# A change to a kernel

A Trainium2 kernel in Tile for eight cores. Each change is traced through the code before it is run; then its result is given, and at the end why.

## The inputs

From the reference program:

~~~python
kernel_name = 'mk_prb_d1_jaxref_r4_e6b66f'
~~~

The reference program's inputs, by name, type and shape, before any split over the cores:

~~~text
L0_attn_x: bfloat16 [1, 4096, 512]
L0_attn_W_attn: bfloat16 [1536, 512]
L0_attn_W_proj: bfloat16 [512, 512]
L0_attn_w_std: bfloat16 [16]
L0_attn_w_rec: bfloat16 [16]
L0_ffn_gate_w: bfloat16 [512, 1536]
L0_ffn_up_w: bfloat16 [512, 1536]
L0_ffn_down_w: bfloat16 [1536, 512]
L0_ffn_gate_scale: bfloat16 [1536]
L0_ffn_up_scale: bfloat16 [1536]
L0_ffn_down_scale: bfloat16 [512]
~~~

## The kernel

This version passes the check below.

~~~python
import concourse.tile as tile
import concourse.bass as bass
from concourse import mybir
from concourse.masks import make_identity
from concourse.kernels.custom_comms.mesh import tile_mesh_allgather_device, tile_mesh_alltoall_device
FP = mybir.dt.float32
BF = mybir.dt.bfloat16
U16 = mybir.dt.uint16
U32 = mybir.dt.uint32
BUD = 1.0
ALU = mybir.AluOpType
AF = mybir.ActivationFunctionType
RG = [list(range(8))]
def input_shard_spec():
    ax = ("core_a", "core_b", "hbm")
    return {
        "L0_attn_w_std": (ax,),
        "L0_attn_w_rec": (ax,),
        "L0_ffn_gate_w": (("core_a", "core_b"), "hbm"),
        "L0_ffn_up_w": (("core_a", "core_b"), "hbm"),
        "L0_ffn_down_w": (("core_a", "core_b"), "hbm"),
    }
def kernel(tc, ins, outs):
    nc = tc.nc
    P = 128
    F = 256
    x2 = ins["L0_attn_x"][0]
    Wa = ins["L0_attn_W_attn"]
    Wp = ins["L0_attn_W_proj"]
    out2 = outs[0][0]
    pid = nc.partition_id()
    NCH, NS = 8, 4
    SC = 1.0 / (32.0 ** 0.5)
    ET = mybir.EngineType
    with tc.sbuf_pool(name="const", bufs=1) as cp, \
         tc.sbuf_pool(name="work", bufs=3) as wp, \
         tc.sbuf_pool(name="pp", bufs=7) as ppool, \
         tc.psum_pool(name="psc", bufs=3) as psc, \
         tc.psum_pool(name="pso", bufs=1) as pso, \
         tc.psum_pool(name="psm", bufs=1) as psm, \
         tc.manual_schedule(engines={ET.PE, ET.Activation, ET.DVE, ET.Pool, ET.SP}):
        xv = x2.rearrange("(t p) c -> p t c", p=P)
        xst = {}
        def load_x(j):
            xst[j] = wp.tile([P, 4, 512], BF, name="xs", bufs=4)
            if j == 0:
                for i in range(4):
                    nc.sync.dma_start(out=xst[0][:, i, :], in_=xv[:, i, :])
            else:
                nc.sync.dma_start(out=xst[j][:], in_=xv[:, 4 * j:4 * j + 4, :])
        wraw = cp.tile([P, 512], BF, name="wraw")
        wvraw = cp.tile([64, 512], BF, name="wvraw")
        wsr = cp.tile([P, 2, 2], BF, name="wsr")
        load_x(0)
        nc.scalar.dma_start(out=wsr[:, 0, :], in_=ins["L0_attn_w_std"][:].partition_broadcast(P))
        nc.scalar.dma_start(out=wsr[:, 1, :], in_=ins["L0_attn_w_rec"][:].partition_broadcast(P))
        nc.gpsimd.dma_start(out=wraw[0:48, :], in_=Wa[bass.ds(pid * 48, 48), :])
        nc.gpsimd.dma_start(out=wraw[48:96, :], in_=Wa[bass.ds(pid * 48 + 384, 48), :])
        nc.gpsimd.dma_start(out=wraw[96:112, :], in_=Wa[bass.ds(pid * 16 + 1280, 16), :])
        nc.gpsimd.dma_start(out=wraw[112:128, :], in_=Wa[bass.ds(pid * 16 + 1408, 16), :])
        nc.gpsimd.dma_start(out=wvraw[:, :], in_=Wa[bass.ds(pid * 64 + 768, 64), :])
        load_x(1)
        load_x(2)
        fraw = cp.tile([P, 3, 768], BF, name="fraw")
        nc.sync.dma_start(out=fraw[:, 0, :], in_=ins["L0_ffn_gate_w"][:])
        nc.sync.dma_start(out=fraw[:, 1, :], in_=ins["L0_ffn_up_w"][:])
        nc.sync.dma_start(out=fraw[:, 2, :].rearrange("p (k i) -> p k i", k=3), in_=ins["L0_ffn_down_w"][:].rearrange("(k p) i -> p k i", p=P))
        load_x(3)
        ident = cp.tile([P, P], BF, name="ident")
        make_identity(nc, ident[:])
        mask = cp.tile([P, P], BF, name="mask")
        nc.gpsimd.memset(mask[:], 1.0)
        nc.gpsimd.affine_select(out=mask[:], in_=mask[:], pattern=[[1, P]], compare_op=ALU.is_ge, fill=0.0, base=0, channel_multiplier=-1)
        shiftt = cp.tile([P, 1], FP, name="shiftt")
        nc.gpsimd.memset(shiftt[:], -60.0)
        wpr = cp.tile([P, 4, 512], BF, name="wpr")
        nc.sync.dma_start(out=wpr[:], in_=Wp[:].rearrange("(k p) c -> p k c", p=P))
        gsr = cp.tile([P, 2, 12], BF, name="gsr")
        nc.sync.dma_start(out=gsr[:, 0, :], in_=ins["L0_ffn_gate_scale"][:].rearrange("(b p) -> p b", p=P))
        nc.sync.dma_start(out=gsr[:, 1, :], in_=ins["L0_ffn_up_scale"][:].rearrange("(b p) -> p b", p=P))
        dsb = cp.tile([P, 512], BF, name="dsb")
        nc.sync.dma_start(out=dsb[:], in_=ins["L0_ffn_down_scale"][:].partition_broadcast(P))
        xres = cp.tile([P, NS, 512], BF, name="xres")
        xrv = x2.rearrange("(s r p) c -> p s r c", p=P, r=8)
        for s in range(NS):
            nc.gpsimd.dma_start(out=xres[:, s, :], in_=xrv[:, s, bass.ds(pid, 1), :].rearrange("p o c -> p (o c)"))
        mt2 = psm.tile([P, 2, F], FP, name="mt2")
        mcnt = [0]
        def mslot():
            mcnt[0] += 1
            return mt2[:, mcnt[0] % 2, :]
        def mslot_bf(n=P):
            return mslot().bitcast(BF).rearrange("p (k t) -> p k t", k=4)[:, :, 0:n]
        def rsqrt(y, v, n):
            t = wp.tile([P, 8], FP, name="nt")[:, 0:n]
            nc.vector.tensor_scalar(t.bitcast(U32), v.bitcast(U32), 1, None, op0=ALU.logical_shift_right)
            nc.vector.tensor_scalar(y.bitcast(U32), t.bitcast(U32), -1, 0x5f3759df, op0=ALU.mult, op1=ALU.add)
            for _ in range(3):
                nc.vector.tensor_tensor(t, y, y, op=ALU.mult)
                nc.vector.scalar_tensor_tensor(t, t, -0.5, v, op0=ALU.mult, op1=ALU.mult)
                nc.vector.scalar_tensor_tensor(y, t, 1.5, y, op0=ALU.add, op1=ALU.mult)
        xnS = [cp.tile([P, 4, 1024], BF, name=f"xnS{s}") for s in range(NS)]
        xnT = [xnS[j // 2][:, :, (j % 2) * 512:(j % 2) * 512 + 512] for j in range(NCH)]
        QT = [cp.tile([P, 512], BF, name=f"QT{j}") for j in range(NCH)]
        KT = [cp.tile([P, 256], BF, name=f"KT{j}") for j in range(NCH)]
        Vx = [cp.tile([P, 4, 2, 33], BF, name=f"Vx{j}") for j in range(NCH)]
        for j in range(NCH):
            nc.gpsimd.memset(Vx[j][:, :, :, 32:33], 1.0)
        aall = [cp.tile([P, 8, 64], BF, name=f"aall{s}") for s in range(NS)]
        wT = cp.tile([P, 4, 2, 2, 32], BF, name="wT")
        wvT = cp.tile([P, 4, 64], BF, name="wvT")
        wpT = cp.tile([P, 4, 512], BF, name="wpT")
        def ln_chunk(j):
            stats = wp.tile([P, 4, 6], FP, name="stats")
            mv = wp.tile([P, 4, 2], FP, name="mv")
            var = wp.tile([P, 4], FP, name="var")
            rstd = wp.tile([P, 4], FP, name="rstd")
            nmr = wp.tile([P, 4], FP, name="nmr")
            for i in range(4):
                nc.vector.bn_stats(out=stats[:, i, :], in_=xst[j][:, i, :])
                nc.vector.bn_aggr(out=mv[:, i, :], in_=stats[:, i, :])
            nc.vector.tensor_scalar(var[:], mv[:, :, 1], 1e-5, None, op0=ALU.add)
            rsqrt(rstd[:], var[:], 4)
            nc.vector.scalar_tensor_tensor(nmr[:], mv[:, :, 0], -1.0, rstd[:], op0=ALU.mult, op1=ALU.mult)
            for i in range(4):
                xn = wp.tile([P, 512], BF, name="xn", bufs=8)
                eng = nc.vector if j < 2 else nc.gpsimd
                eng.tensor_scalar(xn[:], xst[j][:, i, :], rstd[:, i:i + 1], nmr[:, i:i + 1], op0=ALU.mult, op1=ALU.add)
                yield xn
            if j + 4 < NCH:
                load_x(j + 4)
        def head_scalars():
            wsf = cp.tile([P, 4], FP, name="wsf")
            rs = cp.tile([P, 4], FP, name="rs")
            um = cp.tile([P, 2], FP, name="um")
            ca = cp.tile([P, 2], FP, name="ca")
            cb = cp.tile([P, 2], FP, name="cb")
            sq = cp.tile([P, 4], FP, name="sq")
            wsr2 = wsr[:].rearrange("p a b -> p (a b)")
            nc.vector.tensor_scalar(wsf[:], wsr2, 1e-8, None, op0=ALU.max)
            rsqrt(rs[:], wsf[:], 4)
            nc.vector.tensor_tensor(sq[:], rs[:], wsf[:], op=ALU.mult)
            nc.vector.tensor_scalar(um[:], wsr[:, 1, :], 0.1, None, op0=ALU.is_gt)
            nc.vector.tensor_tensor(cb[:], um[:], sq[:, 2:4], op=ALU.mult)
            nc.vector.tensor_scalar(um[:], um[:], -1.0, 1.0, op0=ALU.mult, op1=ALU.add)
            nc.vector.tensor_tensor(ca[:], um[:], sq[:, 0:2], op=ALU.mult)
            return sq, ca, cb
        def prep_w(sq, ca, cb):
            ptw = mslot_bf()
            for k in range(4):
                nc.tensor.transpose(ptw[:, k, :], wraw[:, k * P:(k + 1) * P], ident[:])
            lowt = cp.tile([P, 4, 4, 8], FP, name="lowt")
            for q in range(2):
                for h in range(2):
                    nc.vector.tensor_scalar(wT[:, :, q, h, 0:24], ptw[:, :, q * 48 + h * 24:q * 48 + h * 24 + 24], sq[:, h:h + 1], None, op0=ALU.mult)
                    own = ptw[:, :, 96 + q * 16 + h * 8:96 + q * 16 + h * 8 + 8]
                    oth = ptw[:, :, 96 + (1 - q) * 16 + h * 8:96 + (1 - q) * 16 + h * 8 + 8]
                    nc.vector.tensor_scalar(lowt[:, :, 2 * q + h, :], own, ca[:, h:h + 1], None, op0=ALU.mult)
                    nc.vector.scalar_tensor_tensor(wT[:, :, q, h, 24:32], oth, cb[:, h:h + 1], lowt[:, :, 2 * q + h, :], op0=ALU.mult, op1=ALU.add)
            ptv = mslot_bf(64)
            for k in range(4):
                nc.tensor.transpose(ptv[:, k, :], wvraw[:, k * P:(k + 1) * P], ident[0:64, 0:64])
            nc.vector.tensor_copy(wvT[:], ptv)
        def prep_chunk(j, lns):
            for i in range(4):
                xn = lns[i]
                pt = mslot_bf()
                for k in range(4):
                    nc.tensor.transpose(pt[:, k, :], xn[:, k * P:(k + 1) * P], ident[:])
                if j < 2:
                    nc.scalar.copy(xnT[j][:, :, i * P:(i + 1) * P], pt)
                else:
                    nc.vector.tensor_copy(xnT[j][:, :, i * P:(i + 1) * P], pt)
                yield 0.3
            if j + 1 < NCH:
                lnq[j + 1] = list(ln_chunk(j + 1))
            for hf in range(2):
                c0 = hf * F
                pq = mslot()
                for k in range(4):
                    nc.tensor.matmul(pq, lhsT=wT[:, k].rearrange("p a b c -> p (a b c)"), rhs=xnT[j][:, k, c0:c0 + F], start=(k == 0), stop=(k == 3))
                nc.vector.tensor_copy(QT[j][0:64, c0:c0 + F], pq[0:64, :])
                for par in range(2):
                    nc.vector.tensor_copy(KT[j][64 * par:64 * par + 64, hf * P:(hf + 1) * P], pq[64:128, par * P:(par + 1) * P])
                if j < 1:
                    nc.vector.tensor_copy(QT[j][64:128, c0:c0 + F], QT[j][0:64, c0:c0 + F])
                else:
                    nc.gpsimd.tensor_copy(QT[j][64:128, c0:c0 + F], QT[j][0:64, c0:c0 + F])
                yield 0.53
            pv = mslot().rearrange("p (i d) -> p i d", i=4)
            for i in range(4):
                for k in range(4):
                    nc.tensor.matmul(pv[:, i, :], lhsT=xnT[j][:, k, i * P:(i + 1) * P], rhs=wvT[:, k, :], start=(k == 0), stop=(k == 3))
                if i % 2 == 0:
                    yield 0.27
            nc.vector.tensor_copy(Vx[j][:, :, :, 0:32], pv.rearrange("p i (h d) -> p i h d", h=2))
            yield 0.27
        fe = wp.tile([P, 3 * 768], BF, name="fe", tag="yall", bufs=1)
        fall_ = cp.tile([P, 8, 3 * 768], BF, name="fall")
        fall = fall_[:]
        def quant():
            fr = fraw[:].rearrange("p a b -> p (a b)")
            nc.vector.tensor_scalar(fe[:].bitcast(U16), fr.bitcast(U16), 0x7F80, None, op0=ALU.bitwise_and)
            nc.vector.tensor_scalar(fe[:], fe[:], 2.0 ** -6, 24.0, op0=ALU.max, op1=ALU.mult)
            nc.vector.tensor_tensor(fr, fr, fe[:], op=ALU.add)
            nc.vector.tensor_tensor(fr, fr, fe[:], op=ALU.subtract)
            tile_mesh_allgather_device(tc, fall, fr, "R p f -> S p R f", replica_groups=RG)
            yield 0.0
        base = [cp.tile([P, 512], FP, name=f"base{s}") for s in range(NS)]
        hT = [cp.tile([P, 12, F], BF, name=f"hT{u}") for u in range(2)]
        xo = [cp.tile([P, 4, F], BF, name=f"xo{u}") for u in range(2)]
        def ffn():
            gsf = cp.tile([P, 12], FP, name="gsf")
            usf = cp.tile([P, 12], FP, name="usf")
            nc.vector.tensor_copy(gsf[:], gsr[:, 0, :])
            nc.vector.tensor_scalar(usf[:], gsr[:, 1, :], 0.5, None, op0=ALU.mult)
            def wblk(which, k, b):
                a = which * 768 + (b % 6) * P
                return fall[:, 2 * k + b // 6, a:a + P]
            def up(u, g, w):
                for b in range(4 * g, 4 * g + 4):
                    pu = mslot()
                    for k in range(4):
                        nc.tensor.matmul(pu, lhsT=wblk(1, k, b), rhs=xo[u][:, k, :], start=(k == 0), stop=(k == 3))
                    nc.vector.scalar_tensor_tensor(hT[u][:, b, :], pu, usf[:, b:b + 1], w[:, b % 4, :], op0=ALU.mult, op1=ALU.mult)
                    yield 0.53
            prev = None
            for u in range(2):
                for s2 in range(2):
                    s = 2 * u + s2
                    xsv = xnS[s][:].rearrange("p k (r t) -> p k r t", r=8)
                    nc.vector.tensor_copy(xo[u][:, :, s2 * P:(s2 + 1) * P], xsv[:, :, bass.ds(pid, 1), :].rearrange("p k o t -> p k (o t)"))
                for g in range(3):
                    gb = wp.tile([P, 4, F], BF, name="gb", bufs=2)
                    th = wp.tile([P, 4, F], BF, name="th", bufs=2)
                    w = wp.tile([P, 4, F], BF, name="w", bufs=2)
                    for b in range(4 * g, 4 * g + 4):
                        pg = mslot()
                        for k in range(4):
                            nc.tensor.matmul(pg, lhsT=wblk(0, k, b), rhs=xo[u][:, k, :], start=(k == 0), stop=(k == 3))
                        nc.vector.tensor_scalar(gb[:, b % 4, :], pg, gsf[:, b:b + 1], None, op0=ALU.mult)
                        yield 0.53
                    nc.scalar.activation(th[:], gb[:], AF.Tanh, scale=0.5)
                    nc.gpsimd.tensor_scalar(th[:], th[:], 1.0, None, op0=ALU.add)
                    nc.gpsimd.tensor_tensor(w[:], th[:], gb[:], op=ALU.mult)
                    if prev is not None:
                        yield from up(*prev)
                    prev = (u, g, w)
            yield from up(*prev)
            for s in range(NS):
                u, s2 = s // 2, s % 2
                for hf in range(2):
                    pd = mslot()
                    for b in range(12):
                        nc.tensor.matmul(pd, lhsT=hT[u][:, b, s2 * P:(s2 + 1) * P], rhs=fall[:, 2 * (b // 3) + hf, 1536 + (b % 3) * F:1536 + (b % 3) * F + F], start=(b == 0), stop=(b == 11))
                        if b % 4 == 3 and b < 11:
                            yield 0.53
                    nc.vector.tensor_tensor(base[s][:, hf * F:(hf + 1) * F], pd, dsb[:, hf * F:(hf + 1) * F], op=ALU.mult)
                    yield 0.53
                nc.gpsimd.tensor_tensor(base[s][:], base[s][:], xres[:, s, :], op=ALU.add)
        def prep_proj():
            for o in range(4):
                pt = mslot_bf()
                for k in range(4):
                    nc.tensor.transpose(pt[:, k, :], wpr[:, o, k * P:(k + 1) * P], ident[:])
                nc.vector.tensor_copy(wpT[:, :, o * P:(o + 1) * P], pt)
                yield 0.3
        ars = {}
        def exchange(s):
            ars[s] = cp.tile([P, 8, 64], BF, name=f"ar{s}")
            tile_mesh_alltoall_device(tc, ars[s][:], aall[s][:], replica_groups=RG)
        def finish(s):
            arf = ars[s][:].rearrange("p r f -> p (r f)")
            pt = mslot_bf()
            for k in range(4):
                nc.tensor.transpose(pt[:, k, :], arf[:, k * P:(k + 1) * P], ident[:])
            aT = wp.tile([P, 4, P], BF, name="aT")
            nc.vector.tensor_copy(aT[:], pt)
            yield 0.3
            y = wp.tile([P, 512], BF, name="y")
            for hf in range(2):
                pj = mslot()
                for k in range(4):
                    nc.tensor.matmul(pj, lhsT=aT[:, k, :], rhs=wpT[:, k, hf * F:(hf + 1) * F], start=(k == 0), stop=(k == 3))
                nc.vector.tensor_tensor(y[:, hf * F:(hf + 1) * F], pj, base[s][:, hf * F:(hf + 1) * F], op=ALU.add)
                yield 0.53
            yall = wp.tile([P, 8, 512], BF, name="yall", tag="yall", bufs=1)
            tile_mesh_allgather_device(tc, yall[:], y[:], "R p f -> S p R f", replica_groups=RG)
            nc.sync.dma_start(out=out2[1024 * s:1024 * (s + 1), :].rearrange("(r p) c -> p r c", p=P), in_=yall[:])
        bursts = [(j, m) for j in range(NCH) for m in range(2 * j + 2)]
        pss, pts, pos = {}, {}, {}
        def geom(j, kt):
            off = max(kt - 4 * j, 0) * P
            return off, 512 - off
        def scores(b):
            j, m = b
            pss[b] = [psc.tile([P, 2, 512], FP, name="ps") for _ in range(2)]
            for par in range(2):
                kt = 2 * m + par
                off, n = geom(j, kt)
                jj = kt // 4
                c = ((kt % 4) // 2) * P
                for h in range(2):
                    r = 64 * par + 32 * h
                    nc.tensor.matmul(pss[b][par][:, h, 0:n], lhsT=KT[jj][r:r + 32, c:c + P], rhs=QT[j][r:r + 32, off:512], start=True, stop=True)
        def exps(b):
            j, m = b
            pts[b] = []
            for par in range(2):
                kt = 2 * m + par
                off, n = geom(j, kt)
                p = ppool.tile([P, 2, 512], BF, name="pt")
                nc.scalar.activation(p[:, :, 0:n], pss[b][par][:, :, 0:n], AF.Exp, scale=SC, bias=shiftt[:])
                if kt >= 4 * j:
                    nc.vector.tensor_tensor(p[:, :, 0:P], p[:, :, 0:P], mask[:].rearrange("p (o f) -> p o f", o=1).broadcast_to([P, 2, P]), op=ALU.mult)
                pts[b].append(p)
        def av(b):
            j, m = b
            if m == 0:
                pos[j] = pso.tile([P, 4, 2, 33], FP, name="po")
            po = pos[j]
            for par in range(2):
                kt = 2 * m + par
                off, n = geom(j, kt)
                for qb in range(off // P, 4):
                    for h in range(2):
                        nc.tensor.matmul(po[:, qb, h, :], lhsT=pts[b][par][:, h, qb * P - off:(qb + 1) * P - off], rhs=Vx[kt // 4][:, kt % 4, h, :], start=(kt == 0 and qb == 0 and h == 0), stop=(kt == 4 * j + qb), skip_group_check=True)
            if m == 2 * j + 1:
                rl = wp.tile([P, 4, 2, 1], FP, name="rl")
                nc.vector.reciprocal(rl[:], po[:, :, :, 32:33])
                nc.vector.tensor_tensor(aall[j // 2][:, 4 * (j % 2):4 * (j % 2) + 4, :].rearrange("p q (h d) -> p q h d", h=2), po[:, :, :, 0:32], rl[:].broadcast_to([P, 4, 2, 32]), op=ALU.mult)
        from collections import deque
        queue = deque()
        done = set()
        def run(budget=None, until=None):
            t = 0.0
            while queue:
                if until is not None and until in done:
                    return
                if budget is not None and t >= budget:
                    return
                name, g = queue[0]
                try:
                    t += next(g)
                except StopIteration:
                    done.add(name)
                    queue.popleft()
        def add(name, g):
            queue.append((name, g))
        lnq = {}
        lnq[0] = list(ln_chunk(0))
        sc3 = head_scalars()
        prep_w(*sc3)
        for j in range(NCH):
            def pj_(j=j):
                yield from prep_chunk(j, lnq[j])
            add(("prep", j), pj_())
            if j == 1:
                add("quant", quant())
            if j == 4:
                add("proj", prep_proj())
        add("ffn", ffn())
        run(until=("prep", 0))
        scores(bursts[0])
        prevb = None
        nb = len(bursts)
        for i, b in enumerate(bursts):
            exps(b)
            if i + 1 < nb:
                nj = bursts[i + 1][0]
                if nj != b[0]:
                    run(until=("prep", nj))
                scores(bursts[i + 1])
            if prevb is not None:
                av(prevb)
            prevb = b
            run(budget=BUD)
        av(prevb)
        run()
        for s in range(NS):
            exchange(s)
            add(("fin", s), finish(s))
        run()
~~~

## The check

Each version is built for the chip and then run in the instruction-level simulator with its race detector on. The run must end, and the outputs must be finite and agree with the reference within bounds. A version can fail by a data race, a semaphore race, a deadlock, NaN or inf, wrong values, a read of memory that it has not written, or a refusal by the build. The simulator fills memory that was never written with NaN and refuses most reads of bytes that still belong to an earlier tile. Tile gives a tile its slot at its first write; tiles of one tag take their slots in the order in which the code first writes them, while other ready work may be reordered; a deadlock over slots is found when the kernel is built.

## Change 1, to the kernel above

~~~diff
--- before.py
+++ after.py
@@ -39,6 +39,8 @@
          tc.psum_pool(name="pso", bufs=1) as pso, \
          tc.psum_pool(name="psm", bufs=1) as psm, \
          tc.manual_schedule(engines={ET.PE, ET.Activation, ET.DVE, ET.Pool, ET.SP}):
+        ident = cp.tile([P, P], BF, name="ident")
+        make_identity(nc, ident[:])
         xv = x2.rearrange("(t p) c -> p t c", p=P)
         xst = {}
         def load_x(j):
@@ -49,16 +51,25 @@
             else:
                 nc.sync.dma_start(out=xst[j][:], in_=xv[:, 4 * j:4 * j + 4, :])
         wraw = cp.tile([P, 512], BF, name="wraw")
+        wsw = cp.tile([P, 512], BF, name="wsw")
         wvraw = cp.tile([64, 512], BF, name="wvraw")
-        wsr = cp.tile([P, 2, 2], BF, name="wsr")
+        wsr = cp.tile([P, 2], BF, name="wsr")
+        nc.vector.memset(wsr[:], 1.0)
         load_x(0)
-        nc.scalar.dma_start(out=wsr[:, 0, :], in_=ins["L0_attn_w_std"][:].partition_broadcast(P))
-        nc.scalar.dma_start(out=wsr[:, 1, :], in_=ins["L0_attn_w_rec"][:].partition_broadcast(P))
-        nc.gpsimd.dma_start(out=wraw[0:48, :], in_=Wa[bass.ds(pid * 48, 48), :])
-        nc.gpsimd.dma_start(out=wraw[48:96, :], in_=Wa[bass.ds(pid * 48 + 384, 48), :])
-        nc.gpsimd.dma_start(out=wraw[96:112, :], in_=Wa[bass.ds(pid * 16 + 1280, 16), :])
-        nc.gpsimd.dma_start(out=wraw[112:128, :], in_=Wa[bass.ds(pid * 16 + 1408, 16), :])
-        nc.gpsimd.dma_start(out=wvraw[:, :], in_=Wa[bass.ds(pid * 64 + 768, 64), :])
+        wsv, wrv = ins["L0_attn_w_std"][:], ins["L0_attn_w_rec"][:]
+        for lo, n in ((0, 24), (48, 24), (96, 8), (112, 8)):
+            for h in range(2):
+                nc.sync.dma_start(out=wsr[lo + h * n:lo + h * n + n, 0:1], in_=wsv[h:h + 1].partition_broadcast(n))
+        for lo in (96, 112):
+            for h in range(2):
+                nc.sync.dma_start(out=wsr[lo + h * 8:lo + h * 8 + 8, 1:2], in_=wrv[h:h + 1].partition_broadcast(8))
+        nc.scalar.dma_start(out=wraw[0:48, :], in_=Wa[bass.ds(pid * 48, 48), :])
+        nc.scalar.dma_start(out=wraw[48:96, :], in_=Wa[bass.ds(pid * 48 + 384, 48), :])
+        nc.scalar.dma_start(out=wraw[96:112, :], in_=Wa[bass.ds(pid * 16 + 1280, 16), :])
+        nc.scalar.dma_start(out=wraw[112:128, :], in_=Wa[bass.ds(pid * 16 + 1408, 16), :])
+        nc.scalar.dma_start(out=wsw[112:128, :], in_=Wa[bass.ds(pid * 16 + 1280, 16), :])
+        nc.scalar.dma_start(out=wsw[96:112, :], in_=Wa[bass.ds(pid * 16 + 1408, 16), :])
+        nc.scalar.dma_start(out=wvraw[:, :], in_=Wa[bass.ds(pid * 64 + 768, 64), :])
         load_x(1)
         load_x(2)
         fraw = cp.tile([P, 3, 768], BF, name="fraw")
@@ -66,8 +77,6 @@
         nc.sync.dma_start(out=fraw[:, 1, :], in_=ins["L0_ffn_up_w"][:])
         nc.sync.dma_start(out=fraw[:, 2, :].rearrange("p (k i) -> p k i", k=3), in_=ins["L0_ffn_down_w"][:].rearrange("(k p) i -> p k i", p=P))
         load_x(3)
-        ident = cp.tile([P, P], BF, name="ident")
-        make_identity(nc, ident[:])
         mask = cp.tile([P, P], BF, name="mask")
         nc.gpsimd.memset(mask[:], 1.0)
         nc.gpsimd.affine_select(out=mask[:], in_=mask[:], pattern=[[1, P]], compare_op=ALU.is_ge, fill=0.0, base=0, channel_multiplier=-1)
@@ -84,18 +93,15 @@
         xrv = x2.rearrange("(s r p) c -> p s r c", p=P, r=8)
         for s in range(NS):
             nc.gpsimd.dma_start(out=xres[:, s, :], in_=xrv[:, s, bass.ds(pid, 1), :].rearrange("p o c -> p (o c)"))
-        mt2 = psm.tile([P, 2, F], FP, name="mt2")
-        mcnt = [0]
         def mslot():
-            mcnt[0] += 1
-            return mt2[:, mcnt[0] % 2, :]
-        def mslot_bf(n=P):
+            return psm.tile([P, 512], FP, name="m", tag="m")[:]
+        def mslot_bf(n):
             return mslot().bitcast(BF).rearrange("p (k t) -> p k t", k=4)[:, :, 0:n]
         def rsqrt(y, v, n):
             t = wp.tile([P, 8], FP, name="nt")[:, 0:n]
             nc.vector.tensor_scalar(t.bitcast(U32), v.bitcast(U32), 1, None, op0=ALU.logical_shift_right)
             nc.vector.tensor_scalar(y.bitcast(U32), t.bitcast(U32), -1, 0x5f3759df, op0=ALU.mult, op1=ALU.add)
-            for _ in range(3):
+            for _ in range(2):
                 nc.vector.tensor_tensor(t, y, y, op=ALU.mult)
                 nc.vector.scalar_tensor_tensor(t, t, -0.5, v, op0=ALU.mult, op1=ALU.mult)
                 nc.vector.scalar_tensor_tensor(y, t, 1.5, y, op0=ALU.add, op1=ALU.mult)
@@ -110,91 +116,96 @@
         wT = cp.tile([P, 4, 2, 2, 32], BF, name="wT")
         wvT = cp.tile([P, 4, 64], BF, name="wvT")
         wpT = cp.tile([P, 4, 512], BF, name="wpT")
-        def ln_chunk(j):
+        def ln_chunk(j, extra=False):
             stats = wp.tile([P, 4, 6], FP, name="stats")
             mv = wp.tile([P, 4, 2], FP, name="mv")
-            var = wp.tile([P, 4], FP, name="var")
-            rstd = wp.tile([P, 4], FP, name="rstd")
+            var = wp.tile([P, 6], FP, name="var")
+            rstd = wp.tile([P, 6], FP, name="rstd")
             nmr = wp.tile([P, 4], FP, name="nmr")
+            n = 6 if extra else 4
+            if extra:
+                nc.vector.tensor_scalar(var[:, 4:6], wsr[:], 1e-8, None, op0=ALU.max)
             for i in range(4):
                 nc.vector.bn_stats(out=stats[:, i, :], in_=xst[j][:, i, :])
+            for i in range(4):
                 nc.vector.bn_aggr(out=mv[:, i, :], in_=stats[:, i, :])
-            nc.vector.tensor_scalar(var[:], mv[:, :, 1], 1e-5, None, op0=ALU.add)
-            rsqrt(rstd[:], var[:], 4)
-            nc.vector.scalar_tensor_tensor(nmr[:], mv[:, :, 0], -1.0, rstd[:], op0=ALU.mult, op1=ALU.mult)
+            nc.vector.tensor_scalar(var[:, 0:4], mv[:, :, 1], 1e-5, None, op0=ALU.add)
+            rsqrt(rstd[:, 0:n], var[:, 0:n], n)
+            nc.vector.scalar_tensor_tensor(nmr[:], mv[:, :, 0], -1.0, rstd[:, 0:4], op0=ALU.mult, op1=ALU.mult)
+            xns = []
             for i in range(4):
                 xn = wp.tile([P, 512], BF, name="xn", bufs=8)
-                eng = nc.vector if j < 2 else nc.gpsimd
+                eng = nc.vector if j < 3 else nc.gpsimd
                 eng.tensor_scalar(xn[:], xst[j][:, i, :], rstd[:, i:i + 1], nmr[:, i:i + 1], op0=ALU.mult, op1=ALU.add)
-                yield xn
+                xns.append(xn)
+            if extra:
+                scale_w(var, rstd)
             if j + 4 < NCH:
                 load_x(j + 4)
-        def head_scalars():
-            wsf = cp.tile([P, 4], FP, name="wsf")
-            rs = cp.tile([P, 4], FP, name="rs")
+            return xns
+        rowc = cp.tile([P, 2], FP, name="rowc")
+        def scale_w(var, rstd):
             um = cp.tile([P, 2], FP, name="um")
-            ca = cp.tile([P, 2], FP, name="ca")
-            cb = cp.tile([P, 2], FP, name="cb")
-            sq = cp.tile([P, 4], FP, name="sq")
-            wsr2 = wsr[:].rearrange("p a b -> p (a b)")
-            nc.vector.tensor_scalar(wsf[:], wsr2, 1e-8, None, op0=ALU.max)
-            rsqrt(rs[:], wsf[:], 4)
-            nc.vector.tensor_tensor(sq[:], rs[:], wsf[:], op=ALU.mult)
-            nc.vector.tensor_scalar(um[:], wsr[:, 1, :], 0.1, None, op0=ALU.is_gt)
-            nc.vector.tensor_tensor(cb[:], um[:], sq[:, 2:4], op=ALU.mult)
-            nc.vector.tensor_scalar(um[:], um[:], -1.0, 1.0, op0=ALU.mult, op1=ALU.add)
-            nc.vector.tensor_tensor(ca[:], um[:], sq[:, 0:2], op=ALU.mult)
-            return sq, ca, cb
-        def prep_w(sq, ca, cb):
-            ptw = mslot_bf()
+            nc.vector.tensor_tensor(rowc[:], var[:, 4:6], rstd[:, 4:6], op=ALU.mult)
+            nc.vector.tensor_scalar(um[96:128, 0:1], wsr[96:128, 1:2], 0.1, None, op0=ALU.is_le)
+            nc.vector.tensor_scalar(um[96:128, 1:2], wsr[96:128, 1:2], 0.1, None, op0=ALU.is_gt)
+            nc.vector.tensor_tensor(rowc[96:128, :], rowc[96:128, :], um[96:128, :], op=ALU.mult)
+            nc.vector.tensor_scalar(wraw[:], wraw[:], rowc[:, 0:1], None, op0=ALU.mult)
+            nc.vector.scalar_tensor_tensor(wraw[96:128, :], wsw[96:128, :], rowc[96:128, 1:2], wraw[96:128, :], op0=ALU.mult, op1=ALU.add)
+        def ring(n=1):
+            t = psc.tile([P, 2, 512], FP, name="ps")
+            return t[:, 0, :], t[:, 1, :]
+        def prep_w():
+            b0, b1 = ring()
+            ptw = b0.bitcast(BF).rearrange("p (k t) -> p k t", k=4)[:, :, 0:P]
+            ptv = b1.bitcast(BF).rearrange("p (k t) -> p k t", k=4)[:, :, 0:64]
+            for k in range(4):
+                nc.tensor.transpose(ptv[:, k, :], wvraw[:, k * P:(k + 1) * P], ident[0:64, 0:64])
             for k in range(4):
                 nc.tensor.transpose(ptw[:, k, :], wraw[:, k * P:(k + 1) * P], ident[:])
-            lowt = cp.tile([P, 4, 4, 8], FP, name="lowt")
-            for q in range(2):
-                for h in range(2):
-                    nc.vector.tensor_scalar(wT[:, :, q, h, 0:24], ptw[:, :, q * 48 + h * 24:q * 48 + h * 24 + 24], sq[:, h:h + 1], None, op0=ALU.mult)
-                    own = ptw[:, :, 96 + q * 16 + h * 8:96 + q * 16 + h * 8 + 8]
-                    oth = ptw[:, :, 96 + (1 - q) * 16 + h * 8:96 + (1 - q) * 16 + h * 8 + 8]
-                    nc.vector.tensor_scalar(lowt[:, :, 2 * q + h, :], own, ca[:, h:h + 1], None, op0=ALU.mult)
-                    nc.vector.scalar_tensor_tensor(wT[:, :, q, h, 24:32], oth, cb[:, h:h + 1], lowt[:, :, 2 * q + h, :], op0=ALU.mult, op1=ALU.add)
-            ptv = mslot_bf(64)
-            for k in range(4):
-                nc.tensor.transpose(ptv[:, k, :], wvraw[:, k * P:(k + 1) * P], ident[0:64, 0:64])
-            nc.vector.tensor_copy(wvT[:], ptv)
+            wTv = wT[:].rearrange("p k q h d -> p k (q h) d")
+            nc.scalar.copy(wTv[:, :, :, 0:24], ptw[:, :, 0:96].rearrange("p k (q d) -> p k q d", q=4))
+            nc.scalar.copy(wTv[:, :, :, 24:32], ptw[:, :, 96:128].rearrange("p k (q d) -> p k q d", q=4))
+            nc.scalar.copy(wvT[:], ptv)
+        EARLY = 3
         def prep_chunk(j, lns):
-            for i in range(4):
-                xn = lns[i]
-                pt = mslot_bf()
-                for k in range(4):
-                    nc.tensor.transpose(pt[:, k, :], xn[:, k * P:(k + 1) * P], ident[:])
-                if j < 2:
-                    nc.scalar.copy(xnT[j][:, :, i * P:(i + 1) * P], pt)
+            early = j < EARLY
+            if early:
+                banks = ring()
+            for i2 in range(2):
+                pt = (banks[i2] if early else mslot()).bitcast(BF).rearrange("p (k t) -> p k t", k=4)
+                for i in range(2):
+                    for k in range(4):
+                        nc.tensor.transpose(pt[:, k, i * P:(i + 1) * P], lns[2 * i2 + i][:, k * P:(k + 1) * P], ident[:])
+                dst = xnT[j][:, :, i2 * 256:i2 * 256 + 256]
+                if early and (j == 0 or i2 == 0):
+                    nc.scalar.copy(dst, pt)
                 else:
-                    nc.vector.tensor_copy(xnT[j][:, :, i * P:(i + 1) * P], pt)
-                yield 0.3
-            if j + 1 < NCH:
-                lnq[j + 1] = list(ln_chunk(j + 1))
-            for hf in range(2):
-                c0 = hf * F
+                    nc.vector.tensor_copy(dst, pt)
+                yield 0.55
+            if early:
+                pq, pvb = ring()
+            else:
                 pq = mslot()
-                for k in range(4):
-                    nc.tensor.matmul(pq, lhsT=wT[:, k].rearrange("p a b c -> p (a b c)"), rhs=xnT[j][:, k, c0:c0 + F], start=(k == 0), stop=(k == 3))
-                nc.vector.tensor_copy(QT[j][0:64, c0:c0 + F], pq[0:64, :])
-                for par in range(2):
-                    nc.vector.tensor_copy(KT[j][64 * par:64 * par + 64, hf * P:(hf + 1) * P], pq[64:128, par * P:(par + 1) * P])
-                if j < 1:
-                    nc.vector.tensor_copy(QT[j][64:128, c0:c0 + F], QT[j][0:64, c0:c0 + F])
-                else:
-                    nc.gpsimd.tensor_copy(QT[j][64:128, c0:c0 + F], QT[j][0:64, c0:c0 + F])
-                yield 0.53
-            pv = mslot().rearrange("p (i d) -> p i d", i=4)
+            for k in range(4):
+                nc.tensor.matmul(pq, lhsT=wT[:, k].rearrange("p a b c -> p (a b c)"), rhs=xnT[j][:, k, :], start=(k == 0), stop=(k == 3))
+            nc.vector.tensor_copy(QT[j][0:64, :], pq[0:64, :])
+            pk = pq[64:128, :].rearrange("p (a b t) -> p a b t", a=2, b=2)
+            for par in range(2):
+                nc.vector.tensor_copy(KT[j][64 * par:64 * par + 64, :].rearrange("p (a t) -> p a t", a=2), pk[:, :, par, :])
+            if early:
+                nc.vector.tensor_copy(QT[j][64:128, :], QT[j][0:64, :])
+            else:
+                nc.gpsimd.tensor_copy(QT[j][64:128, :], QT[j][0:64, :])
+            yield 1.05
+            pv = (pvb if early else mslot())[:, 0:F].rearrange("p (i d) -> p i d", i=4)
             for i in range(4):
                 for k in range(4):
                     nc.tensor.matmul(pv[:, i, :], lhsT=xnT[j][:, k, i * P:(i + 1) * P], rhs=wvT[:, k, :], start=(k == 0), stop=(k == 3))
-                if i % 2 == 0:
-                    yield 0.27
             nc.vector.tensor_copy(Vx[j][:, :, :, 0:32], pv.rearrange("p i (h d) -> p i h d", h=2))
-            yield 0.27
+            if j + 1 < NCH:
+                lnq[j + 1] = ln_chunk(j + 1) if j + 1 >= 2 else lnq[j + 1]
+            yield 0.55
         fe = wp.tile([P, 3 * 768], BF, name="fe", tag="yall", bufs=1)
         fall_ = cp.tile([P, 8, 3 * 768], BF, name="fall")
         fall = fall_[:]
@@ -207,8 +218,8 @@
             tile_mesh_allgather_device(tc, fall, fr, "R p f -> S p R f", replica_groups=RG)
             yield 0.0
         base = [cp.tile([P, 512], FP, name=f"base{s}") for s in range(NS)]
-        hT = [cp.tile([P, 12, F], BF, name=f"hT{u}") for u in range(2)]
-        xo = [cp.tile([P, 4, F], BF, name=f"xo{u}") for u in range(2)]
+        hT = cp.tile([P, 12, 512], BF, name="hT")
+        xo = cp.tile([P, 4, 512], BF, name="xo")
         def ffn():
             gsf = cp.tile([P, 12], FP, name="gsf")
             usf = cp.tile([P, 12], FP, name="usf")
@@ -217,73 +228,69 @@
             def wblk(which, k, b):
                 a = which * 768 + (b % 6) * P
                 return fall[:, 2 * k + b // 6, a:a + P]
-            def up(u, g, w):
-                for b in range(4 * g, 4 * g + 4):
+            def up(g, w):
+                for b in range(2 * g, 2 * g + 2):
                     pu = mslot()
                     for k in range(4):
-                        nc.tensor.matmul(pu, lhsT=wblk(1, k, b), rhs=xo[u][:, k, :], start=(k == 0), stop=(k == 3))
-                    nc.vector.scalar_tensor_tensor(hT[u][:, b, :], pu, usf[:, b:b + 1], w[:, b % 4, :], op0=ALU.mult, op1=ALU.mult)
-                    yield 0.53
+                        nc.tensor.matmul(pu, lhsT=wblk(1, k, b), rhs=xo[:, k, :], start=(k == 0), stop=(k == 3))
+                    nc.vector.scalar_tensor_tensor(hT[:, b, :], pu, usf[:, b:b + 1], w[:, b % 2, :], op0=ALU.mult, op1=ALU.mult)
+                    yield 1.05
             prev = None
-            for u in range(2):
-                for s2 in range(2):
-                    s = 2 * u + s2
-                    xsv = xnS[s][:].rearrange("p k (r t) -> p k r t", r=8)
-                    nc.vector.tensor_copy(xo[u][:, :, s2 * P:(s2 + 1) * P], xsv[:, :, bass.ds(pid, 1), :].rearrange("p k o t -> p k (o t)"))
-                for g in range(3):
-                    gb = wp.tile([P, 4, F], BF, name="gb", bufs=2)
-                    th = wp.tile([P, 4, F], BF, name="th", bufs=2)
-                    w = wp.tile([P, 4, F], BF, name="w", bufs=2)
-                    for b in range(4 * g, 4 * g + 4):
-                        pg = mslot()
-                        for k in range(4):
-                            nc.tensor.matmul(pg, lhsT=wblk(0, k, b), rhs=xo[u][:, k, :], start=(k == 0), stop=(k == 3))
-                        nc.vector.tensor_scalar(gb[:, b % 4, :], pg, gsf[:, b:b + 1], None, op0=ALU.mult)
-                        yield 0.53
-                    nc.scalar.activation(th[:], gb[:], AF.Tanh, scale=0.5)
-                    nc.gpsimd.tensor_scalar(th[:], th[:], 1.0, None, op0=ALU.add)
-                    nc.gpsimd.tensor_tensor(w[:], th[:], gb[:], op=ALU.mult)
-                    if prev is not None:
-                        yield from up(*prev)
-                    prev = (u, g, w)
+            for s in range(NS):
+                xsv = xnS[s][:].rearrange("p k (r t) -> p k r t", r=8)
+                nc.vector.tensor_copy(xo[:, :, s * P:(s + 1) * P], xsv[:, :, bass.ds(pid, 1), :].rearrange("p k o t -> p k (o t)"))
+            for g in range(6):
+                gb = wp.tile([P, 2, 512], BF, name="gb", bufs=2)
+                th = wp.tile([P, 2, 512], BF, name="th", bufs=2)
+                w = wp.tile([P, 2, 512], BF, name="w", bufs=2)
+                for b in range(2 * g, 2 * g + 2):
+                    pg = mslot()
+                    for k in range(4):
+                        nc.tensor.matmul(pg, lhsT=wblk(0, k, b), rhs=xo[:, k, :], start=(k == 0), stop=(k == 3))
+                    nc.vector.tensor_scalar(gb[:, b % 2, :], pg, gsf[:, b:b + 1], None, op0=ALU.mult)
+                    yield 1.05
+                nc.scalar.activation(th[:], gb[:], AF.Tanh, scale=0.5)
+                nc.gpsimd.tensor_scalar(th[:], th[:], 1.0, None, op0=ALU.add)
+                nc.gpsimd.tensor_tensor(w[:], th[:], gb[:], op=ALU.mult)
+                if prev is not None:
+                    yield from up(*prev)
+                prev = (g, w)
             yield from up(*prev)
             for s in range(NS):
-                u, s2 = s // 2, s % 2
-                for hf in range(2):
-                    pd = mslot()
-                    for b in range(12):
-                        nc.tensor.matmul(pd, lhsT=hT[u][:, b, s2 * P:(s2 + 1) * P], rhs=fall[:, 2 * (b // 3) + hf, 1536 + (b % 3) * F:1536 + (b % 3) * F + F], start=(b == 0), stop=(b == 11))
-                        if b % 4 == 3 and b < 11:
-                            yield 0.53
-                    nc.vector.tensor_tensor(base[s][:, hf * F:(hf + 1) * F], pd, dsb[:, hf * F:(hf + 1) * F], op=ALU.mult)
-                    yield 0.53
+                pd = mslot()
+                for b in range(12):
+                    nc.tensor.matmul(pd.rearrange("p (r f) -> p r f", r=2), lhsT=hT[:, b, s * P:(s + 1) * P], rhs=fall[:, 2 * (b // 3):2 * (b // 3) + 2, 1536 + (b % 3) * F:1536 + (b % 3) * F + F], start=(b == 0), stop=(b == 11))
+                    if b % 4 == 3 and b < 11:
+                        yield 1.05
+                nc.vector.tensor_tensor(base[s][:], pd, dsb[:], op=ALU.mult)
                 nc.gpsimd.tensor_tensor(base[s][:], base[s][:], xres[:, s, :], op=ALU.add)
+                yield 1.05
         def prep_proj():
-            for o in range(4):
-                pt = mslot_bf()
-                for k in range(4):
-                    nc.tensor.transpose(pt[:, k, :], wpr[:, o, k * P:(k + 1) * P], ident[:])
-                nc.vector.tensor_copy(wpT[:, :, o * P:(o + 1) * P], pt)
-                yield 0.3
+            for o in range(2):
+                pt = mslot_bf(256)
+                for o2 in range(2):
+                    for k in range(4):
+                        nc.tensor.transpose(pt[:, k, o2 * P:(o2 + 1) * P], wpr[:, 2 * o + o2, k * P:(k + 1) * P], ident[:])
+                nc.vector.tensor_copy(wpT[:, :, o * F:(o + 1) * F], pt)
+                yield 0.55
         ars = {}
         def exchange(s):
             ars[s] = cp.tile([P, 8, 64], BF, name=f"ar{s}")
             tile_mesh_alltoall_device(tc, ars[s][:], aall[s][:], replica_groups=RG)
         def finish(s):
             arf = ars[s][:].rearrange("p r f -> p (r f)")
-            pt = mslot_bf()
+            pt = mslot_bf(P)
             for k in range(4):
                 nc.tensor.transpose(pt[:, k, :], arf[:, k * P:(k + 1) * P], ident[:])
             aT = wp.tile([P, 4, P], BF, name="aT")
             nc.vector.tensor_copy(aT[:], pt)
             yield 0.3
             y = wp.tile([P, 512], BF, name="y")
-            for hf in range(2):
-                pj = mslot()
-                for k in range(4):
-                    nc.tensor.matmul(pj, lhsT=aT[:, k, :], rhs=wpT[:, k, hf * F:(hf + 1) * F], start=(k == 0), stop=(k == 3))
-                nc.vector.tensor_tensor(y[:, hf * F:(hf + 1) * F], pj, base[s][:, hf * F:(hf + 1) * F], op=ALU.add)
-                yield 0.53
+            pj = mslot()
+            for k in range(4):
+                nc.tensor.matmul(pj, lhsT=aT[:, k, :], rhs=wpT[:, k, :], start=(k == 0), stop=(k == 3))
+            nc.vector.tensor_tensor(y[:], pj, base[s][:], op=ALU.add)
+            yield 1.05
             yall = wp.tile([P, 8, 512], BF, name="yall", tag="yall", bufs=1)
             tile_mesh_allgather_device(tc, yall[:], y[:], "R p f -> S p R f", replica_groups=RG)
             nc.sync.dma_start(out=out2[1024 * s:1024 * (s + 1), :].rearrange("(r p) c -> p r c", p=P), in_=yall[:])
@@ -348,9 +355,9 @@
         def add(name, g):
             queue.append((name, g))
         lnq = {}
-        lnq[0] = list(ln_chunk(0))
-        sc3 = head_scalars()
-        prep_w(*sc3)
+        lnq[0] = ln_chunk(0, extra=True)
+        prep_w()
+        lnq[1] = ln_chunk(1)
         for j in range(NCH):
             def pj_(j=j):
                 yield from prep_chunk(j, lnq[j])
~~~

### Trace

1. The hunks in order.
   - `ident` and `make_identity` move to the top.
   - `wsw` [128,512] BF is new. `wsr` becomes [P,2], gets a vector memset, and is filled by twelve sync DMAs. The `Wa` loads move to the scalar queue.
   - `mslot` returns a fresh [P,512] tile of tag `m` (bufs=1) in place of halves of `mt2`. `rsqrt` runs 2 iterations.
   - `ln_chunk` returns a list, takes `extra`, and `var`/`rstd` widen to 6 columns.
   - `head_scalars` gives way to `scale_w`, which scales `wraw` before the transposes.
   - `ring` takes tiles from `psc` under the name `ps`. `prep_w` and `prep_chunk` for j<3 use it.
   - The FFN, projection and finish work at N=512. `lnq[1]` is filled early.

2. Writers of the new bytes. Column 0 of `wsr` gets rows 0-23, 24-47 (lo=0), 48-71, 72-95 (lo=48), 96-103, 104-111, 112-119, 120-127: all 128. Column 1 gets 96-127 by DMA and 1.0 elsewhere from the memset, so `var[:, 4:6]` is fully defined. Only rows 96-127 of `wsw` are written, and the only read is `wsw[96:128, :]`. `um` is written and read on 96:128. No unwritten read here.

3. Is the weight algebra kept? The old code gave wT[q,h,24:32] = own·ca + oth·cb, with own at 96+16q+8h and oth at the other q. The new `wsw[112:128]` holds the 1280 rows and `wsw[96:112]` the 1408 rows, which is the swap. `rowc` column 0 on 96:128 is sqrt(std)·(rec<=0.1), column 1 is sqrt(rec)·(rec>0.1). These equal ca and cb. Rows 0-95 are scaled by sqrt(std) of head h, matching `sq[:, h:h+1]`. The low rows are rounded to bf16 one time more, a small cost. All operands of the 96:128 operations start in quadrant 3, so no two-quadrant VectorE input arises.

4. Is `rsqrt` accurate enough at two iterations? The initial guess is off by about 3.4e-2; Newton gives about 1.8e-3, then about 5e-6. This is below bf16 resolution. With n=6, `t[:, 0:6]` fits in the 8 columns, and `var` columns 0:4 and 4:6 are both written before the call.

5. The layout in `prep_w`. `wTv` is [P,4,4,32]; ptw 0:96 split by q=4 is 24 wide at q*48+h*24, and 96:128 split by 4 is 8 wide. Both agree with the destinations 0:24 and 24:32. Each bank bitcast to BF is 1024 elements, 4×256, so `ptv` (64 wide) and `ptw` (128 wide) each sit within one bank. The transpose outputs are even unit-step runs on 4-byte starts.

6. PSUM space: `psc` 3 × 2 banks = 6, `pso` 1056 bytes = 1 bank, `psm` 2048 bytes = 1 bank. Total 8, provided `ring` and `scores` share one tag. Both give name="ps", so the name serves. It fits exactly, as before.

7. Can a `ring` tile held over a yield starve `scores`? Run the schedule.
   - Before the loop, prep_w takes one tile, and prep 0 takes two in turn; all are read out before or independently of the loop. scores(0,0) takes two.
   - i=0: exps(0,0); scores(0,1); run(1.0) starts prep 1: 0.55, then 1.1, stop. Both banks are written and copied, so that tile can be released.
   - i=1: exps(0,1); the next burst is (1,0), so run(until prep 1) does pq and pv, finishing that tile; scores(1,0); run: quant, then prep 2's transposes.
   - i=2: exps(1,0); scores(1,1); run does prep 2's pq at 1.05 and stops. This tile R is open, pv still to come.
   - i=3: exps(1,1) reads both tiles of (1,1); scores(1,2) takes those two slots while R keeps the third; run then does pv and frees R.

   Three slots cover two score tiles plus R, under strict rotation as well as under any-free allocation. PE never waits for an instruction that stands after it on PE, because the exps that free the slots depend only on earlier scores. No cycle closes.

8. `mslot` with one slot: each user is in the sequential `queue`, only its head advances, and `scores`/`av` use other pools. `pd` stays open over yields of the FFN, but no other `mslot` call enters before its DVE read. The accumulation group is alone in its bank; the `pv` groups complete one after another, so a later start clearing the bank's bits hurts none of them.

9. `prep_chunk` indices. `pq` is N=512, one bank. `pk` splits 512 as a=2, b=2, t=128; the old copy placed half hf, part par at KT columns hf*128, so a=hf and b=par match. Transposes for i2, i go to columns i*128 of 256, and dst is i2*256, so tokens keep their order.

10. `lnq` and slots. `pj_` evaluates `lnq[j]` when its generator starts. lnq[1] exists; prep 1 sets lnq[2] after its own transposes, and so on. `xn` has 8 slots: chunks 0 and 1 fill them, and chunk 2 needs chunk 0's, whose transposes were traced in prep 0. load_x(4) and load_x(5) wait on VectorE reads of chunks 0 and 1, which wait on no later sync transfer.

11. FFN. xo column s*128 matches the old u,s2 placement; 6 groups of 2 blocks cover b=0..11, and w[:, b%2] follows. `w` has two slots: up(g-1) reads its w inside iteration g, before w of g+1 is written. `pd` viewed as [P,2,256] against fall[:, 2(b//3):+2, ...] is the old hf pair joined, N=512. The `y` addition has one PSUM input, `pj`.

12. Space. `hT`, `xo` and the gb/th/w tiles keep their bytes. `wsw` adds 1024, `lowt` frees 512, and the removed scalars free a little, so growth is about 0.4 KiB. The printed large tiles sum to about 206,500 bytes and the small ones to about 1,000, against about 208 KiB: over 5 KiB remain. Any scratch inside the mesh helpers is not printed.

13. Do the moved DMAs stay legal? ScalarE's queue is HWDGE and these are plain copies. `pid` already feeds gpsimd DMA addresses and VectorE slices, so it is usable on more than one engine. The small `wsr` DMAs write distinct bytes, with the memset ordered before them by Tile's dependency tracking. Columns 0 and 1 on rows 96-127 lie side by side; the Trainium skill warns that sub-512-byte transfers do read-modify-write, but names a lost write only for accumulating DMAs, so this remains a slight doubt on silicon and no byte overlap for a race detector.

14. Forecast. The riskiest new access is the `ring` tile left open between pq and pv in prep 2. It is closed by `exps(b)` standing before `scores(bursts[i + 1])`, which returns two of three slots. The remaining doubts are SBUF headroom and `pid` on the scalar queue. A pass is expected.

Verdict before the run: it passes the check (chance of passing: 82 in 100).

### Result

The version passed the check.

## Why change 1 passed

A near version read memory that it had not written, or went out of bounds:

~~~text
concourse.bass_interp.WorkerFailure: Worker process crashed during simulation: 2 (exit code 1), 4 (exit code 1), 5 (exit code 1), 7 (exit code 1), 8 (exit code 1)
Worker 2 raised RuntimeError: Attempt to read data for sbuf tensor wsr_129 (id: 10) accessed memory that's partially uninitialized
(The other workers' errors are in this exception's `raised`, and on stderr.)
~~~

From that version to this one:

~~~diff
--- before.py
+++ after.py
@@ -55,12 +55,13 @@
         wvraw = cp.tile([64, 512], BF, name="wvraw")
         wsr = cp.tile([P, 2], BF, name="wsr")
+        nc.vector.memset(wsr[:], 1.0)
         load_x(0)
         wsv, wrv = ins["L0_attn_w_std"][:], ins["L0_attn_w_rec"][:]
         for lo, n in ((0, 24), (48, 24), (96, 8), (112, 8)):
             for h in range(2):
-                nc.gpsimd.dma_start(out=wsr[lo + h * n:lo + h * n + n, 0:1], in_=wsv[h:h + 1].partition_broadcast(n))
+                nc.sync.dma_start(out=wsr[lo + h * n:lo + h * n + n, 0:1], in_=wsv[h:h + 1].partition_broadcast(n))
         for lo in (96, 112):
             for h in range(2):
-                nc.gpsimd.dma_start(out=wsr[lo + h * 8:lo + h * 8 + 8, 1:2], in_=wrv[h:h + 1].partition_broadcast(8))
+                nc.sync.dma_start(out=wsr[lo + h * 8:lo + h * 8 + 8, 1:2], in_=wrv[h:h + 1].partition_broadcast(8))
         nc.scalar.dma_start(out=wraw[0:48, :], in_=Wa[bass.ds(pid * 48, 48), :])
         nc.scalar.dma_start(out=wraw[48:96, :], in_=Wa[bass.ds(pid * 48 + 384, 48), :])
~~~

The break that a run shows is in `wsr`. `nc.vector.tensor_scalar(var[:, 4:6], wsr[:], 1e-8, None, op0=ALU.max)` reads both columns on all 128 partitions. The eight `wsv` DMAs cover column 0 completely, but the four `wrv` DMAs cover column 1 only on rows 96 to 127. The other 96 elements of column 1 have one writer: `nc.vector.memset(wsr[:], 1.0)`.

The near version lacks that memset. Its run stopped with "Attempt to read data for sbuf tensor wsr_129 ... partially uninitialized". The message does not name the reader, but the diff leaves every other line as printed, and the only other readers of `wsr`, the two `um` lines, read only `wsr[96:128, 1:2]`, which the DMAs fill; so the reader is this `tensor_scalar`. The same diff also moves the DMAs from gpsimd to sync, which alters no byte covered.

The rule comes from the stated check: a version can fail by a read of memory that it has not written. By the code, the 96 results end in column 1 of `rowc` outside rows 96 to 127, and only `rowc[96:128, 1:2]` is read there, so the memset matters for definedness and not for the output values. What a chip would do without it is not run.

The memset and the later DMAs overlap in `wsr`; Tile's dependency tracking orders them.

The trace in hindsight. The forecast was right. Step 2 decided it: it listed the rows of both columns and credited the memset with the rest of column 1. Step 14 ranked the `ring` tile as riskiest; the near run broke at `wsr` instead.

Step 7 is too narrow in "depend only on earlier scores": each `exps` also needs `pp` slots that earlier `av` calls free. With seven slots these are the `av` of bursts three and four back, which stand earlier on PE, so its conclusion holds.

Step 12 is false in "206,500 bytes" and "over 5 KiB remain". The large printed tiles sum to 207,488 bytes: 141,952 in `const`, 51,200 in `work`, 14,336 in `pp`. The small ones add 936, making 208,424, so about 4,400 bytes of about 212,800 remain before padding and helper scratch, less than 5 KiB.

The pass settles the space doubt and `pid` on the scalar queue for the build and simulator. Helper scratch rested on unprinted lines; step 13's doubt about small DMAs on silicon stays open, not run.

To carry over. When a tile is filled by DMAs over partial rows and columns and a later instruction reads the whole tile, list the rows written in each column and find a writer for every remaining element, even where its result is never used.
